# A change to a kernel

A Trainium2 kernel in raw Bass. Each change is traced through the code before it is run; then its result is given, and at the end why.

## The inputs

The reference program's inputs, by name, type and shape:

~~~text
L0_attn_x: float32 [16, 256, 128]
L0_attn_W_qkv: float32 [384, 128]
L0_attn_W_out: float32 [128, 128]
L0_ffn_centroids: float32 [16, 128]
L0_ffn_expert_biases: float32 [16]
L0_ffn_Wr: float32 [16, 128, 128]
L0_ffn_br: float32 [16, 128]
L0_ffn_Ws: float32 [2, 128, 128]
L0_ffn_bs: float32 [2, 128]
L1_attn_ln_gamma: float32 [128]
L1_attn_ln_beta: float32 [128]
L1_attn_w_qkv: float32 [128, 3072]
L1_attn_w_out: float32 [1024, 128]
L1_ffn_w1_w: float32 [512, 128]
L1_ffn_w1_s: float32 [512]
L1_ffn_w2_w: float32 [512, 128]
L1_ffn_w2_s: float32 [512]
L1_ffn_h1_w: float32 [512, 512]
L1_ffn_h1_s: float32 [512]
L1_ffn_h2_w: float32 [512, 512]
L1_ffn_h2_s: float32 [512]
L1_ffn_w3_w: float32 [128, 512]
L1_ffn_w3_s: float32 [128]
~~~

## The kernel

This version passes the check below. Parts that the changes do not touch are left out, as marked.

~~~python
import concourse.bass as bass
from concourse import mybir
# ... lines 3 to 8 stand in the diff
    AX = mybir.AxisListType
    P = 128
    SEQS, LEN, E = x.shape
    T = LEN // P
    EPS = 1e-5
    LA_GROUPS, LA_PER_GROUP, LA_D = 4, 4, 8
    LA_HEADS = LA_GROUPS * LA_PER_GROUP
    EXPERTS, PER_BANK = 16, 4
    UNITS_B = T * EXPERTS // PER_BANK
    HEADS, D = 16, 64
    PAIRS = HEADS // 2
    INNER = HEADS * D
    BLK = 512
    BLOCKS = 3 * INNER // BLK
    HID_T = 512 // P
    LAYERS = 4
    CHUNKS = 4
    CHUNK = SEQS * T // CHUNKS
    LA, MOE, SA, FFN = range(LAYERS)
    ctx = ExitStack()
    with ctx:
        def sb(name, shape, dt=F32):
            return ctx.enter_context(nc.sbuf_tensor(name, shape, dt))
        def sem(name):
# ... lines 33 to 39 stand in the diff
        ve = sb("ve", [P, T])
        rstd = sb("rstd", [P, T])
        nhalf = sb("nhalf", [P, CHUNK])
        yn = sb("yn", [P, T, E])
        xa = sb("xa", [P, T, E])
        xn = sb("xn", [P, T, E])
# ... lines 46 to 49 left out
        sm = sb("sm", [P, LA_HEADS, LA_D + 1])
        iota = sb("iota", [P, EXPERTS])
        half = sb("half", [2, P])
        rope = sb("rope", [P, T, 2, 2, D])
# ... lines 54 to 61 stand in the diff
        bs = sb("bs", [2, E])
        gb = sb("gb", [P, 2])
        w_qkv = sb("w_qkv", [P, 3 * INNER])
        w_out = sb("w_out", [P, PAIRS, E])
        w1T = sb("w1T", [P, HID_T * P])
        w2T = sb("w2T", [P, HID_T * P])
        h1T = sb("h1T", [P, HID_T, HID_T * P])
        h2T = sb("h2T", [P, HID_T, HID_T * P])
        w3T = sb("w3T", [P, HID_T, E])
        fs = sb("fs", [P, 4, HID_T])
# ... lines 72 to 92 stand in the diff
        NT = Y[:, 256:256 + LEN]
        s_x = [sem(f"s_x{c}") for c in range(CHUNKS)]
        s_ident, s_const = sem("s_ident"), sem("s_const")
# ... lines 96 to 102 stand in the diff
        n_rstd = [sem(f"n_rstd{r}") for r in range(5)]
        n_yn = [sem(f"n_yn{r}") for r in range(5)]
        n_x = [sem(f"n_x{r}") for r in range(5)]
        n_xn = [sem(f"n_xn{r}") for r in range(5)]
        n_u = [sem(f"n_u{r}") for r in range(5)]
        n_tp = [sem(f"n_tp{r}") for r in range(5)]
        n_xnT = [sem(f"n_xnT{r}") for r in range(5)]
        v_chain = [sem(f"v_chain{r}") for r in range(5)]
        p_chain = [sem(f"p_chain{r}") for r in range(5)]
        def reached(count):
            return max(count, 0) if isinstance(count, int) else count
# ... lines 114 to 120 left out
        def i_is(i, *ns):
            return isinstance(i, int) and i in ns
        class Chain:
# ... lines 124 to 134 left out
            def end(self):
                assert self.k == self.n, (self.k, self.n)
# ... lines 137 to 149 left out
        def seq_cols(buf, i):
            return buf[:, bass.ds(i * LEN, LEN)] if not isinstance(i, int) else buf[:, i * LEN:(i + 1) * LEN]
        POST = [0, 1, 1, 1, 1]
        PRE = [1, 1, 2, 1, 0]
        ROUNDS = [a + b for a, b in zip(POST, PRE)]
        def norm_vector(dve, r, ch, y_of, y_count=1):
# ... lines 156 to 162 left out
            def post_stats(i, p):
                dve.wait_ge(y_ready[r - 1], (i + 1) * y_count)
# ... lines 165 to 182 left out
            def pre_apply(k):
                final = k == PRE[r] - 1
                def piece(i, p):
# ... lines 186 to 190 left out
                    for t in range(T):
                        src = tile_of(X, i, t).rearrange("p a e -> p (a e)") if k == 0 else xa[:, t, :]
                        ins = nc.vector.tensor_scalar((xn if final else xa)[:, t, :], src, mv[:, t, 0:1],
                                                      rstd[:, t:t + 1], ALU.subtract, ALU.mult)
# ... lines 195 to 199 left out
            pieces = [post_stats, post_apply] if POST[r] else []
            for k in range(PRE[r]):
                pieces += [pre_stats(k), pre_apply(k)]
            return pieces
        def norm_marks(r):
            return T * ROUNDS[r] + (T if PRE[r] == 2 else 0)
        def norm_pool(pool, r, i, k):
# ... lines 207 to 214 left out
            if k == ROUNDS[r] - 1 and r == 1:
                pool.wait_ge(n_xn[r], i + 1)
                nc.gpsimd.tensor_copy(seq_tiles(U, i), xn[:, :, :]).then_inc(n_u[r], 1)
# ... lines 218 to 223 left out
        def norm_scalar(act, r, i, NT=NT):
            act.wait_ge(n_tp[r], i + 1)
            if r == 2:
                ins = nc.scalar.activation(seq_cols(XnT, i), NT, ACT.Identity, bias=gb[:, 1:2], scale=gb[:, 0:1])
            else:
                ins = nc.scalar.activation(seq_cols(XnT, i), NT, ACT.Copy)
            ins.then_inc(n_xnT[r], 1)
        def layer_begins(eng, l):
            eng.wait_ge(n_xnT[l], SEQS)
# ... lines 233 to 242 stand in the diff
        qk = carve(2, BLK)
# ... lines 244 to 250 stand in the diff
        den = carve(T * LA_HEADS)
        rden = carve(T * LA_HEADS)
        o = carve(T, E)
# ... lines 254 to 256 left out
        STB = TB[:, 256:256 + LA_HEADS * VA]
        SC = bank[4:8]
        N = NB[:, 0:T * LA_HEADS * VA]
        NH = N.rearrange("p (h c) -> p h c", c=VA)
        a_neg, a_exp, a_feat, a_qb, a_kb, a_va = (
            sem(n) for n in ("a_neg", "a_exp", "a_feat", "a_qb", "a_kb", "a_va"))
        a_s, a_m = sem("a_s"), sem("a_m")
        a_kt, a_ktok, a_sg, a_state = (sem(n) for n in ("a_kt", "a_ktok", "a_sg", "a_state"))
        a_nd, a_den, a_rden, a_o, a_ot, a_oT = (
            sem(n) for n in ("a_nd", "a_den", "a_rden", "a_o", "a_ot", "a_oT"))
        G4 = LA_GROUPS
        UNITS_A = 2 * LA_GROUPS
        def la_qk_tensor(pe, i, p):
            pe.wait_ge(x_ready[LA], i + 1)
            pe.wait_ge(a_feat, reached(i))
            nc.tensor.matmul(QKB[:, 0:LEN], la_qkv[:, 0:E], xT[:, p, :], start=True, stop=True)
            nc.tensor.matmul(QKB[:, LEN:2 * LEN], la_qkv[:, E:2 * E], xT[:, p, :], start=True, stop=True)\
                .then_inc(a_qk, 1)
        def la_v_tensor(pe, i, p):
            pe.wait_ge(x_ready[LA], i + 1)
            pe.wait_ge(a_state, reached(i))
            for t in range(T):
                ins = nc.tensor.matmul(TB[:, t * E:(t + 1) * E], xT[:, p, t * P:(t + 1) * P],
                                       la_qkv[:, 2 * E:3 * E], start=True, stop=True)
            ins.then_inc(a_v, 1)
        def la_feat_vector(dve, i, p, part):
            if part == 0:
# ... lines 284 to 295 left out
        def la_v_scalar(act, i, p):
            act.wait_ge(a_v, i + 1)
# ... lines 298 to 319 left out
        def la_mask_vector(dve, i, g, t):
# ... lines 321 to 324 left out
            nc.vector.tensor_tensor(at[:, u % 4, :, :], SC[u % 4][:, :].rearrange("p (j l) -> p j l", j=LA_PER_GROUP),
                                    tri4, ALU.mult).then_inc(a_m, 1)
# ... lines 327 to 331 left out
        def la_ktok_scalar(act, i):
            act.wait_ge(a_kt, i + 1)
            act.wait_ge(a_sg, reached(i))
            nc.scalar.activation(ktok, KTB, ACT.Copy).then_inc(a_ktok, 1)
        def la_state_tensor(pe, i, p):
            pe.wait_ge(a_ktok, i + 1)
            nc.tensor.matmul(STB, ktok, va[:, p, 0, :], start=True, stop=True).then_inc(a_sg, 1)
# ... lines 339 to 378 left out
        def la_turn_scalar(act, i):
            act.wait_ge(a_ot, i + 1)
            act.wait_ge(y_ready[LA], reached(i))
            nc.scalar.activation(oT, TB[:, 0:LEN], ACT.Copy).then_inc(a_oT, 1)
        def la_out_tensor(pe, i):
# ... lines 384 to 387 left out
            ins.then_inc(y_ready[LA], 1)
# ... lines 389 to 394 left out
        z_chain, z_stats, z_ve, z_rstd, z_xn, z_tp, z_xnT = (
            sem(n) for n in ("z_chain", "z_stats", "z_ve", "z_rstd", "z_xn", "z_tp", "z_xnT"))
# ... lines 397 to 406 left out
        def first_apply_vector(dve, c):
# ... lines 408 to 410 left out
            for k in range(CHUNK):
                ins = nc.vector.tensor_scalar(zxn[:, c % 2, k, :], X[:, c * CHUNK + k, :],
                                              zmv[:, c % 2, k, 0:1], zrstd[:, c % 2, k:k + 1],
                                              ALU.subtract, ALU.mult)
# ... lines 415 to 431 left out
        def first_turn_scalar(act, c):
            act.wait_ge(z_tp, c + 1)
            for k in range(2):
                ins = nc.scalar.activation(XnT[:, (2 * c + k) * BLK:(2 * c + k + 1) * BLK],
# ... lines 436 to 442 stand in the diff
        nm = carve(T)
        ez = carve(T, EXPERTS)
# ... lines 445 to 448 left out
        oh = carve(2, T, EXPERTS)
        gates = carve(2, T, EXPERTS)
        gT = carve(2, LEN)[0:EXPERTS, :, :]
# ... lines 452 to 458 stand in the diff
            return XB[(p * (UNITS_B - T) + (b - 1) * T + t) % 4] if b else XB0[t]
        b_z, b_nm, b_e, b_g, b_gt, b_gs, b_sh, b_acc = (
            sem(n) for n in ("b_z", "b_nm", "b_e", "b_g", "b_gt", "b_gs", "b_sh", "b_acc"))
        y_ready[MOE] = b_acc
        b_x = sem("b_x")
        b_tmp, b_pair, b_tsum = sem("b_tmp"), sem("b_pair"), sem("b_tsum")
        ACCS = 1 + EXPERTS - PER_BANK + 1
        def added(i, e, t):
            return (i * ACCS + 1 + e - PER_BANK) * T + t + 1
        def moe_router_tensor(pe, i, p):
            pe.wait_ge(x_ready[MOE], i + 1)
            pe.wait_ge(b_gs, reached(i))
            for t in range(T):
                ins = nc.tensor.matmul(RB[:, t * EXPERTS:(t + 1) * EXPERTS], xT[:, p, t * P:(t + 1) * P],
                                       centT[:, :], start=True, stop=True)
            ins.then_inc(b_z, 1)
        def moe_gates_tensor(pe, i, p):
            pe.wait_ge(b_g, i + 1)
            for t in range(T):
                ins = nc.tensor.transpose(RB[0:EXPERTS, 256 + t * P:256 + (t + 1) * P], gates[:, p, t, :],
# ... lines 479 to 481 left out
        def moe_router_vector(dve, ch, i, p, part):
            if part == 0:
                dve.wait_ge(b_z, i + 1)
                bias = ebias[:, :].rearrange("p (o e) -> p o e", o=1).to_broadcast([P, T, EXPERTS])
                dve.wait_ge(b_e, reached(i))
                ch.mark(nc.vector.tensor_tensor(zr, RB[:, 0:T * EXPERTS].rearrange("p (t e) -> p t e", t=T),
# ... lines 488 to 492 left out
                nc.vector.tensor_scalar(nm, t8[:, :, 0], -1.0, None, ALU.mult).then_inc(b_nm, 1)
                for t in range(T):
                    ch.mark(nc.vector.max_index(ix8[:, t, :], t8[:, t, :], zr[:, t, :]))
                ch.need()
                ch.mark(nc.vector.tensor_copy(ixf, ix8[:, :, 0:2]))
# ... lines 498 to 520 left out
        def moe_gates_scalar(act, i, p):
            act.wait_ge(b_gt, i + 1)
            act.wait_ge(b_sh, reached(i - 1))
            nc.scalar.activation(gT[:, p, :], RB[0:EXPERTS, 256:256 + LEN], ACT.Copy).then_inc(b_gs, 1)
# ... lines 525 to 534 left out
        def moe_unit_tensor(pe, i, p, u):
# ... lines 536 to 541 left out
            ins = nc.tensor.matmul(unit_bank(p, b, t)[:, :], xT[:, p, t * P:(t + 1) * P],
                                   WrT[:, b * BLK:(b + 1) * BLK], start=True, stop=True)
            ins.then_inc(b_x, 1)
        def moe_start_vector(dve, i, p):
            dve.wait_ge(b_sh, i + 1)
            for t in range(T):
                nc.vector.tensor_tensor(acc[:, p, t, :], SHB[:, t * E:(t + 1) * E],
                                        tile_of(U, i, t).rearrange("p a e -> p (a e)"), ALU.add)\
                    .then_inc(b_acc, 1)
        def moe_units_vector(dve, i, p, b, half_):
            if half_ == 0:
                for t in range(T):
                    dve.wait_ge(b_x, i * UNITS_B + b * T + t + 1)
            for k in range(half_ * PER_BANK // 2, (half_ + 1) * PER_BANK // 2):
                e = b * PER_BANK + k
                for t in range(T):
                    dve.wait_ge(b_acc, reached(added(i, e - 1, t)))
                    ins = nc.vector.scalar_tensor_tensor(
                        acc[:, p, t, :], unit_bank(p, b, t)[:, k * E:(k + 1) * E], gates[:, p, t, e:e + 1],
                        acc[:, p, t, :], ALU.mult, ALU.add)
                    ins.then_inc(b_acc, 1)
        def moe_block_scalar(act, i, p):
            for t in range(T):
                act.wait_ge(b_x, i * UNITS_B + t + 1)
                if t == 0:
                    act.wait_ge(b_tsum, reached(i))
                for e in range(PER_BANK):
                    ins = nc.scalar.activation(tmp[:, t, e, :], XB0[t][:, e * E:(e + 1) * E], ACT.Copy,
# ... lines 570 to 578 left out
        def moe_end_vector(dve, i, p):
            dve.wait_ge(b_tsum, i + 1)
            dve.wait_ge(b_acc, (i + 1) * T * ACCS - T)
# ... lines 582 to 588 stand in the diff
        pr = carve(2, T, LEN)
        pn = carve(2, T, LEN)
        pT = carve(2, T, LEN)
        oTs = carve(2, PAIRS, LEN)
        rc = carve(2, BLK)
        rs_ = carve(2, BLK)
        rq = carve(2, BLK)
        nmax = carve(HEADS, T)
        psum_ = carve(HEADS, T)
        prec = carve(HEADS, T)
# ... lines 599 to 604 stand in the diff
        c_mul = sem("c_mul")
        c_rope = sem("c_rope")
        slots = [[] for _ in range(HEADS)]
        for t in range(T):
            for b in range(BLOCKS):
                slots[t * BLOCKS + b].append(("rope" if b < 4 else "v", t, b))
                if b < 4:
                    slots[t * BLOCKS + b + 3].append(("turn", t, b))
        order = [u for s in slots for u in s]
        JUNITS = len(order)
        place = {u: k for k, u in enumerate(order)}
        ROPES, TURNS = 4 * T, JUNITS - 4 * T
# ... lines 617 to 622 stand in the diff
            bank_ = JB[k % 2]
            if order[(k - 2) % JUNITS][0] == "rope":
                pe.wait_ge(c_jv, reached(i * ROPES + jcount(k - 1, ("rope",))))
            else:
                pe.wait_ge(c_js, reached(i * TURNS + jcount(k - 1, ("v", "turn"))))
            if kind == "turn":
                pe.wait_ge(c_rope, i * ROPES + 4 * t + b + 1)
                for q in range(4):
                    ins = nc.tensor.transpose(bank_[:, q * P:(q + 1) * P], rq[:, b % 2, q * P:(q + 1) * P],
# ... lines 632 to 640 stand in the diff
            if kind != "rope":
                return
            k = place[unit]
            ru = 4 * t + b
            dve.wait_ge(c_junit, i * JUNITS + k + 1)
            dve.wait_ge(c_rope, reached(i * ROPES + ru - 1))
            src = JB[k % 2][:, :].rearrange("p (h s d) -> p h s d", s=2, d=D // 2)
            def table(m):
                return rope[:, t, b // 2, m, :].rearrange("p (o s d) -> p o s d", o=1, s=2)\
                    .to_broadcast([P, BLK // D, 2, D // 2])
            dst = [a[:, b % 2, :].rearrange("p (h s d) -> p h s d", s=2, d=D // 2) for a in (rc, rs_)]
            nc.vector.tensor_tensor(dst[0], src, table(0), ALU.mult)
            nc.vector.tensor_tensor(dst[1], src[:, :, ::-1, :], table(1), ALU.mult).then_inc(c_jv, 1)
        def sa_unit_pool(pool, i, p, unit):
# ... lines 655 to 659 left out
            before = ("turn", t, b - 2) if b >= 2 else ("turn", (t - 1) % T, b + 2)
            back = 0 if b >= 2 or t > 0 else 1
            pool.wait_ge(c_junit, reached((i - back) * JUNITS + place[before] + 1))
            nc.gpsimd.tensor_tensor(rq[:, b % 2, :], rc[:, b % 2, :], rs_[:, b % 2, :], ALU.add)\
                .then_inc(c_rope, 1)
        def sa_unit_scalar(act, i, p, unit):
# ... lines 666 to 668 left out
            k = place[unit]
            act.wait_ge(c_junit, i * JUNITS + k + 1)
            bank_ = JB[k % 2]
            if kind == "v":
                dst = V[:, p, t, (b - 4) * BLK:(b - 3) * BLK]
                src = bank_[:, :]
            else:
                dst = (QT if b < 2 else KT)[:, p, 4 * (b % 2):4 * (b % 2) + 4, t * P:(t + 1) * P]
                src = bank_[:, :].rearrange("p (q l) -> p q l", q=4)
            nc.scalar.activation(dst, src, ACT.Copy).then_inc(c_js, 1)
        def sa_scores_tensor(pe, i, p, h):
            n = i * HEADS + h
# ... lines 681 to 703 left out
        def sa_norm_vector(dve, i, h):
# ... lines 705 to 709 left out
            for t in range(T):
                ins = nc.vector.tensor_scalar(pn[:, h % 2, t, :], pr[:, h % 2, t, :], prec[:, h, t:t + 1], None,
                                              ALU.mult)
            ins.then_inc(c_pn, 1)
        def sa_turn_tensor(pe, i, h):
            n = i * HEADS + h
# ... lines 716 to 722 left out
        def sa_turn_scalar(act, i, h):
            n = i * HEADS + h
            act.wait_ge(c_t, n + 1)
            act.wait_ge(c_v, reached(n - 1))
            nc.scalar.activation(pT[:, h % 2, :, :], PB[h % 2][:, :].rearrange("p (t q) -> p t q", t=T), ACT.Copy)\
                .then_inc(c_pte, 1)
        def sa_pv_tensor(pe, i, p, h):
            n = i * HEADS + h
            pe.wait_ge(c_pte, n + 1)
            if h % 2 == 0:
                pe.wait_ge(c_oe, reached(i * PAIRS + h // 2))
            rows = slice(D * (h % 2), D * (h % 2) + D)
# ... lines 735 to 738 left out
        def sa_pv_scalar(act, i, p, h):
            act.wait_ge(c_v, i * HEADS + h + 1)
            act.wait_ge(y_ready[SA], reached(i - 1))
            nc.scalar.activation(oTs[:, p, h // 2, :], OB[:, 0:LEN], ACT.Copy).then_inc(c_oe, 1)
        def sa_out_tensor(pe, i, p):
            pe.wait_ge(c_oe, (i + 1) * PAIRS)
            pe.wait_ge(n_xnT[3], reached(i))
            for t in range(T):
                for q in range(PAIRS):
                    ins = nc.tensor.matmul(Yt[:, t, :], oTs[:, p, q, t * P:(t + 1) * P], w_out[:, q, :],
                                           start=(q == 0), stop=(q == PAIRS - 1))
            ins.then_inc(y_ready[SA], 1)
        NORM_LAG, TURN_LAG, PV_LAG = 1, 2, 3
# ... lines 752 to 767 stand in the diff
        GB, UB = (bank[1], bank[3]), (bank[2], bank[4])
# ... lines 769 to 783 stand in the diff
                act.wait_ge(d_g, 2 * i + m + 1)
                act.wait_ge(d_gg, reached(2 * (i - 1) + m + 1))
                for k in range(2):
                    ob = 2 * m + k
# ... lines 788 to 794 stand in the diff
                nc.vector.scalar_tensor_tensor(gg[:, m, :, :].rearrange("p k l -> p (k l)"),
                                               tg[:, m, :, :].rearrange("p k l -> p (k l)"), 1.0, GB[m][:, :],
# ... lines 797 to 819 stand in the diff
            xv = x.rearrange("b (t p) e -> p (b t) e", p=P)
            ov = out.rearrange("b (t p) e -> p (b t) e", p=P)
            for c in range(CHUNKS):
                part = slice(c * CHUNK, (c + 1) * CHUNK)
                sp.dma_start(X[:, part, :], xv[:, part, :]).then_inc(s_x[c], 16)
# ... lines 825 to 829 left out
            sp.dma_start(la_qkv[:, :], w["L0_attn_W_qkv"]).then_inc(s_w[LA], 16)
            sp.dma_start(la_out[:, :], w["L0_attn_W_out"]).then_inc(s_w[LA], 16)
            for dst, src in ((centT[:, :], w["L0_ffn_centroids"]), (WrT[:, :], w["L0_ffn_Wr"]),
                             (br[:, :], w["L0_ffn_br"]), (WsT[:, :, :], w["L0_ffn_Ws"]), (bs[:, :], w["L0_ffn_bs"]),
                             (ebias[:, :], w["L0_ffn_expert_biases"].to_broadcast([P, EXPERTS]))):
                sp.dma_start(dst, src).then_inc(s_w[MOE], 16)
            for dst, src in ((gb[:, 0:1], w["L1_attn_ln_gamma"]), (gb[:, 1:2], w["L1_attn_ln_beta"]),
                             (w_qkv[:, :], w["L1_attn_w_qkv"]),
                             (w_out[:, :, :], w["L1_attn_w_out"].rearrange("(q p) e -> p q e", p=P))):
                sp.dma_start(dst, src).then_inc(s_w[SA], 16)
            for dst, src in ((w1T[:, :], w["L1_ffn_w1_w"]), (w2T[:, :], w["L1_ffn_w2_w"]),
                             (h1T[:, :, :], w["L1_ffn_h1_w"].rearrange("(k p) o -> p k o", p=P)),
                             (h2T[:, :, :], w["L1_ffn_h2_w"].rearrange("(k p) o -> p k o", p=P)),
                             (w3T[:, :, :], w["L1_ffn_w3_w"].rearrange("(k p) o -> p k o", p=P)),
                             (fs[:, :, :], w["L1_ffn_scales"]),
                             (s3[:, :], w["L1_ffn_w3_s"].to_broadcast([P, E]))):
                sp.dma_start(dst, src).then_inc(s_w[FFN], 16)
# ... lines 847 to 851 left out
        def _(pool):
# ... lines 853 to 857 left out
            pool_xT(pool, LA, 0, 0)
            pool_xT(pool, LA, 1, 1)
            def la_step(i, p):
                if not i_is(i, 0, 1):
                    norm_pool(pool, 1, i - LA_LAG, 0)
                if i_is(i, 0):
# ... lines 864 to 869 stand in the diff
            for i in range(SEQS - LA_LAG, SEQS):
                for k in range(ROUNDS[1]):
                    norm_pool(pool, 1, i, k)
            layer_begins(pool, MOE)
            pool_xT(pool, MOE, 0, 0)
            pool_xT(pool, MOE, 1, 1)
            def moe_step(i, p):
                moe_block_pool(pool, i)
                for k in range(ROUNDS[2]):
                    if k == ROUNDS[2] - 1 and not i_is(i, SEQS - 2, SEQS - 1):
                        pool_xT(pool, MOE, i + 2, p)
                    if not i_is(i, 0):
                        norm_pool(pool, 2, i - 1, k)
            over_sequences(pool, moe_step)
# ... lines 884 to 896 stand in the diff
                            sa_unit_pool(pool, i + 1, 1 - p, u)
                    if h in SA_ROUND_SLOTS and not (i_is(i, 0)):
                        norm_pool(pool, 3, i - 1, SA_ROUND_SLOTS.index(h))
            over_sequences(pool, sa_step)
# ... lines 901 to 910 stand in the diff
            norm_pool(pool, 4, SEQS - 1, 0)
        @block.vector
        def _(dve):
            chains = [Chain(dve, v_chain[r], n) for r, n in enumerate(
                (norm_marks(0), norm_marks(1), norm_marks(2), norm_marks(3), norm_marks(4)))]
            def run_piece(r, pieces, k, i, p):
                ch = chains[r]
                if k == 0:
                    ch.begin(i)
# ... lines 920 to 926 stand in the diff
                    first_stats_vector(dve, c + 1)
                first_apply_vector(dve, c)
            dve.wait_ge(s_const, 16 * 7)
            for part in range(2):
                la_feat_vector(dve, 0, 0, part)
            n1 = norm_vector(dve, 1, chains[1], lambda p: Yt)
            def la_step(i, p):
                more, live = not i_is(i, SEQS - 1, SEQS), not i_is(i, SEQS)
                for g in range(LA_GROUPS):
# ... lines 936 to 941 left out
                    if g == 1 and more:
                        la_feat_vector(dve, i + 1, 1 - p, 0)
                    if not i_is(i, 0, 1):
                        run_piece(1, n1, g, i - LA_LAG, p)
                    if live:
                        la_mask_vector(dve, i, g, 1)
                    if g == 2 and more:
# ... lines 949 to 951 left out
            for k in range(len(n1)):
                run_piece(1, n1, k, SEQS - 1, 1)
            layer_begins(dve, MOE)
            dve.wait_ge(s_w[MOE], 16 * 6)
            nc.vector.tensor_tensor(Wsh[:, :], WsT[:, 0, :], WsT[:, 1, :], ALU.add).then_inc(s_wsh, 1)
            dve.wait_ge(s_wsh, 1)
            nc.vector.tensor_scalar(Wsh[:, :], Wsh[:, :], 0.5, None, ALU.mult).then_inc(s_wsh, 1)
            rch = Chain(dve, b_rch, MOE_ROUTER_MARKS)
            rch.begin(0)
            for part in range(2):
                moe_router_vector(dve, rch, 0, 0, part)
            rch.end()
            n2 = norm_vector(dve, 2, chains[2], lambda p: acc[:, p, :, :], T * ACCS)
            def moe_step(i, p):
                moe_start_vector(dve, i, p)
                for slot, works in enumerate(MOE_SLOTS):
                    moe_units_vector(dve, i, p, 1 + slot // 2, slot % 2)
                    for what, part in works:
                        if what == "norm" and not i_is(i, 0):
                            run_piece(2, n2, part, i - 1, 1 - p)
                        if what == "router" and not i_is(i, SEQS - 1):
                            if part == 0:
                                rch.begin(i + 1)
                            moe_router_vector(dve, rch, i + 1, 1 - p, part)
                moe_end_vector(dve, i, p)
            over_sequences(dve, moe_step)
# ... lines 978 to 985 stand in the diff
                if at:
                    sa_norm_vector(dve, at[0], at[2])
                if not i_is(i, SEQS):
                    sa_max_vector(dve, i, h)
            def sa_step(i, p):
                for h in range(HEADS):
                    sa_slot(i, p, h)
# ... lines 993 to 998 stand in the diff
            for h in range(SA_DRAIN):
                sa_slot(SEQS, 0, h)
            for k in range(len(n3)):
                run_piece(3, n3, k, SEQS - 1, 1)
            layer_begins(dve, FFN)
            dve.wait_ge(s_w[FFN], 16 * 7)
            nc.vector.tensor_scalar(s1h[:, :], fs[:, 0, :], 0.5, None, ALU.mult).then_inc(s_fs, 1)
# ... lines 1006 to 1025 stand in the diff
        def _(act):
            for c in range(CHUNKS):
                first_turn_scalar(act, c)
            act.wait_ge(s_va, 1)
# ... lines 1030 to 1033 left out
            def la_step(i, p):
                more = not i_is(i, SEQS - 1, SEQS)
                if more:
# ... lines 1037 to 1040 left out
                if more:
# ... lines 1042 to 1044 left out
                if more:
# ... lines 1046 to 1049 left out
            layer_begins(act, MOE)
            act.wait_ge(s_w[SA], 16 * 4)
# ... lines 1052 to 1065 left out
            layer_begins(act, SA)
            for u in order:
# ... lines 1068 to 1080 left out
            def sa_step(i, p):
                for h in range(HEADS):
# ... lines 1083 to 1085 left out
            over_sequences(act, sa_step)
            for h in range(SA_DRAIN):
                sa_slot(SEQS, 0, h)
# ... lines 1089 to 1095 stand in the diff
                    for k in range(2):
                        ob = 2 * m + k
                        ins = nc.scalar.activation(dst[:, ob, :], HB[m][:, k * LEN:(k + 1) * LEN], ACT.Gelu,
# ... lines 1099 to 1105 stand in the diff
                act.wait_ge(d_y, reached(i))
                gelu(i, 1, f2, d_m2, d_a2)
            over_sequences(act, ffn_step)
        @block.tensor
        def _(pe):
# ... lines 1111 to 1114 left out
            pe.wait_ge(s_w[LA], 32)
# ... lines 1116 to 1118 left out
            def la_step(i, p):
                more, live = not i_is(i, SEQS - 1, SEQS), not i_is(i, SEQS)
                for g in range(LA_GROUPS):
# ... lines 1122 to 1132 left out
                    if g == 0 and more:
                        la_qk_tensor(pe, i + 1, 1 - p)
                    if g == 1 and more:
# ... lines 1136 to 1138 left out
                if more:
# ... lines 1140 to 1146 left out
            layer_begins(pe, MOE)
            pe.wait_ge(s_w[MOE], 16 * 6)
# ... lines 1149 to 1157 left out
            def moe_step(i, p):
                more = not i_is(i, SEQS - 1)
                if more:
# ... lines 1161 to 1165 left out
                if more:
# ... lines 1167 to 1171 left out
            over_sequences(pe, moe_step, 4)
            norm_tensor(pe, 2, SEQS - 2)
# ... lines 1174 to 1179 stand in the diff
                if not i_is(i, SEQS):
                    sa_scores_tensor(pe, i, p, h)
# ... lines 1182 to 1192 left out
            def sa_step(i, p):
                for h in range(HEADS):
# ... lines 1195 to 1198 left out
            for h in range(SA_DRAIN):
                sa_slot(SEQS, 0, h)
# ... lines 1201 to 1222 stand in the diff
    "L0_ffn_centroids": lambda a: a.T,
    "L0_ffn_expert_biases": lambda a: a[None, :],
    "L0_ffn_Wr": lambda a: a.transpose(2, 0, 1).reshape(a.shape[2], -1),
# ... lines 1226 to 1239 left out
def _constants(np):
# ... lines 1241 to 1250 left out
    c["half"] = np.full((2, 128), 0.5, f)
# ... lines 1252 to 1260 left out
def kernel(**inputs):
# ... lines 1262 to 1276 left out
    shape = inputs["L0_attn_x"].shape
# ... lines 1278 to 1281 left out
~~~

## The check

Each version is built for the chip and then run in the instruction-level simulator with its race detector on. The run must end, and the outputs must be finite and agree with the reference within bounds. A version can fail by a data race, a semaphore race, a deadlock, NaN or inf, wrong values, a read of memory that it has not written, or a refusal by the build. The simulator fills memory that was never written with NaN and refuses most reads of bytes that still belong to an earlier tile. The race detector takes semaphore waits and drains, with what follows from them, as order. Queue order serves between TensorE's matmuls and transposes, except in the row-tile case below; on another engine it does not order a compute instruction's write after an earlier compute instruction's read, whatever the distance. It also counts as data races, when nothing orders them, two engines on one PSUM bank and 32-partition quadrant, reads included; two matmuls from different row tiles of one tiling mode into one bank and quadrant; and two Pool instructions in which different Q7 cores both read or both write the same 16 partitions, the cores being counted from each operand's start partition. A wait on an engine's compute instruction covers its earlier compute instructions. Most reads of SBUF or PSUM bytes last written under another tensor's name are refused, padding included.

## Change 1, to the kernel above

~~~diff
--- before.py
+++ after.py
@@ -3,6 +3,7 @@
 from contextlib import ExitStack
 def block_kernel(nc, x, w, const, out):
     F32 = mybir.dt.float32
+    F32R = mybir.dt.float32r
     U32 = mybir.dt.uint32
     ALU = mybir.AluOpType
     ACT = mybir.ActivationFunctionType
@@ -33,7 +34,6 @@
             return ctx.enter_context(nc.semaphore(name))
         X = sb("X", [P, SEQS * T, E])
         XnT = sb("XnT", [P, SEQS * LEN])
-        U = sb("U", [P, SEQS * T, E])
         xT = sb("xT", [P, 2, LEN])
         stat = sb("stat", [P, T, 6])
         mv = sb("mv", [P, T, 2])
@@ -54,8 +54,8 @@
         la_qkv = sb("la_qkv", [P, 3 * E])
         la_out = sb("la_out", [P, E])
         centT = sb("centT", [P, EXPERTS])
+        ix8 = sb("ix8", [P, T, 8], U32)
         ebias = sb("ebias", [P, EXPERTS])
-        WrT = sb("WrT", [P, EXPERTS * E])
         br = sb("br", [EXPERTS, E])
         WsT = sb("WsT", [P, 2, E])
         Wsh = sb("Wsh", [P, E])
@@ -72,21 +72,48 @@
         s1h = sb("s1h", [P, HID_T])
         s12 = sb("s12", [P, HID_T])
         s3 = sb("s3", [P, E])
-        WORK = 2 * (2 * PAIRS * LEN + T * INNER) + 3 * 2 * LEN * 2 + 2 * PAIRS * LEN + 6 * BLK + 8 * HEADS
-        work = sb("work", [P, WORK])
-        top = [0]
-        def carve(*shape):
-            n = 1
-            for s in shape:
-                n *= s
-            a = work[:, top[0]:top[0] + n]
-            top[0] += n
-            assert top[0] <= WORK
-            names = "abcde"[:len(shape)]
-            if len(shape) > 1:
-                a = a.rearrange(f"p ({' '.join(names)}) -> p {' '.join(names)}",
-                                **{c: s for c, s in zip(names, shape)})
-            return a
+        first_set, second_set, third_set = ExitStack(), ExitStack(), ExitStack()
+        def carver(work, size):
+            top = [0]
+            def carve(*shape):
+                n = 1
+                for s in shape:
+                    n *= s
+                a = work[:, top[0]:top[0] + n]
+                top[0] += n
+                assert top[0] <= size
+                names = "abcde"[:len(shape)]
+                if len(shape) > 1:
+                    a = a.rearrange(f"p ({' '.join(names)}) -> p {' '.join(names)}",
+                                    **{c: s for c, s in zip(names, shape)})
+                return a
+            return carve
+        FIRST = 11900
+        U = first_set.enter_context(nc.sbuf_tensor("U", [P, SEQS * T, E], F32))
+        WrT = first_set.enter_context(nc.sbuf_tensor("WrT", [P, EXPERTS * E], F32))
+        work = first_set.enter_context(nc.sbuf_tensor("work", [P, FIRST], F32))
+        first_set.close()
+        SECOND = 2 * (2 * PAIRS * LEN + T * INNER) + 3 * 2 * LEN * 2 + 2 * PAIRS * LEN + 6 * BLK + 8 * HEADS
+        assert SECOND >= SEQS * T * E + EXPERTS * E + FIRST
+        work2 = second_set.enter_context(nc.sbuf_tensor("work2", [P, SECOND], F32))
+        w_hi = second_set.enter_context(nc.sbuf_tensor("w_hi", [P, 3 * INNER], F32R))
+        w_lo = second_set.enter_context(nc.sbuf_tensor("w_lo", [P, 3 * INNER], F32R))
+        sx_hi = second_set.enter_context(nc.sbuf_tensor("sx_hi", [P, LEN], F32R))
+        sx_lo = second_set.enter_context(nc.sbuf_tensor("sx_lo", [P, LEN], F32R))
+        second_set.close()
+        THIRD = 2 * 2 * 2 * LEN + 3 * HID_T * LEN + 2 * T * E
+        work3 = third_set.enter_context(nc.sbuf_tensor("work3", [P, THIRD], F32))
+        def pair(name, *shape):
+            return [third_set.enter_context(nc.sbuf_tensor(f"{name}_{part}", [P, *shape], F32R))
+                    for part in ("hi", "lo")]
+        w1S, w2S = pair("w1", HID_T * P), pair("w2", HID_T * P)
+        h1S, h2S = pair("h1", HID_T, HID_T * P), pair("h2", HID_T, HID_T * P)
+        xS, hS, f1S = pair("fx", LEN), pair("fh", HID_T, LEN), pair("ff", HID_T, LEN)
+        third_set.close()
+        def split_product(out, a, b, start, stop):
+            for k, (x_, y_) in enumerate(((a[1], b[0]), (a[0], b[1]), (a[0], b[0]))):
+                ins = nc.tensor.matmul(out, x_, y_, start=start and k == 0, stop=stop and k == 2)
+            return ins
         bank = [ctx.enter_context(nc.psum_tensor(f"bank{b}", [P, BLK], F32)) for b in range(8)]
         Y = bank[0]
         Yt = Y[:, 0:T * E].rearrange("p (t e) -> p t e", t=T)
@@ -96,7 +123,7 @@
         s_w = [sem(f"s_w{l}") for l in range(LAYERS)]
         s_out = sem("s_out")
         s_nhalf, s_va, s_wsh, s_fs, b_rch = (sem(n) for n in ("s_nhalf", "s_va", "s_wsh", "s_fs", "b_rch"))
-        x_ready = [sem(f"x_ready{l}") for l in range(LAYERS)]
+        x_ready = [sem(f"x_ready{l}") for l in (LA, MOE)]
         a_qk, a_v = sem("a_qk"), sem("a_v")
         y_ready = [sem(f"y_ready{l}") for l in range(LAYERS)]
         n_stats = [sem(f"n_stats{r}") for r in range(5)]
@@ -233,10 +260,10 @@
             if l == 1:
                 eng.wait_ge(n_u[1], SEQS)
         def pool_xT(pool, l, i, p):
-            last_use, per_seq = ((a_v, 1), (b_x, UNITS_B), (c_junit, JUNITS), (d_u, 2))[l]
+            last_use, per_seq = ((a_v, 1), (b_x, UNITS_B))[l]
             pool.wait_ge(last_use, reached(per_seq * (i - 1)))
             nc.gpsimd.tensor_copy(xT[:, p, :], seq_cols(XnT, i)).then_inc(x_ready[l], 1)
-        top[0] = 0
+        carve = carver(work, FIRST)
         VA = LA_D + 1
         neg = carve(BLK)
         ex = carve(BLK)
@@ -244,7 +271,6 @@
         qblk = carve(2, LA_PER_GROUP, LEN)
         kblk = carve(2, LA_GROUPS, LEN)
         va = carve(2, T, LA_HEADS * VA)
-        va_all = work[:, top[0] - 2 * T * LA_HEADS * VA:top[0]]
         at = carve(4, LA_PER_GROUP, P)
         ktok = carve(P)
         state = carve(LA_HEADS * VA)
@@ -436,7 +462,7 @@
                                            ZB[2 * (c % 2) + k][:, :], ACT.Copy)
             ins.then_inc(z_xnT, 1)
         LA_LAG = 2
-        top[0] = 0
+        carve = carver(work, FIRST)
         zr = carve(T, EXPERTS)
         t8 = carve(T, 8)
         ixf = carve(T, 2)
@@ -452,7 +478,6 @@
         acc = carve(2, T, E)
         tmp = carve(T, PER_BANK, E)
         tsum = carve(T, E)
-        ix8 = sb("ix8", [P, T, 8], U32)
         RB, SHB = bank[1], bank[0]
         XB0, XB = bank[2:4], bank[4:8]
         def unit_bank(p, b, t):
@@ -582,7 +607,7 @@
             nc.vector.tensor_tensor(acc[:, p, :, :], acc[:, p, :, :], tsum, ALU.add).then_inc(b_acc, T)
         MOE_SLOTS = ((("norm", 0),), (("router", 0), ("norm", 1)), (("norm", 2),), (("router", 1), ("norm", 3)),
                      (("norm", 4),), (("norm", 5),))
-        top[0] = 0
+        carve = carver(work2, SECOND)
         QT = carve(2, PAIRS, LEN)
         KT = carve(2, PAIRS, LEN)
         V = carve(2, T, INNER)
@@ -599,6 +624,7 @@
         SB_, PB, OB, JB = bank[1:3], bank[3:5], bank[5], bank[6:8]
         c_s, c_max, c_exp, c_rec, c_pn, c_t, c_pte, c_v, c_oe = (
             sem(n) for n in ("c_s", "c_max", "c_exp", "c_rec", "c_pn", "c_t", "c_pte", "c_v", "c_oe"))
+        c_whi, c_w, c_xhi, c_x = (sem(n) for n in ("c_whi", "c_w", "c_xhi", "c_x"))
         c_junit = sem("c_junit")
         c_jv = sem("c_jv")
         c_js = sem("c_js")
@@ -617,6 +643,21 @@
         def jcount(k, kinds):
             whole = sum(u[0] in kinds for u in order)
             return (k // JUNITS) * whole + sum(u[0] in kinds for u in order[:k % JUNITS])
+        PROJECTIONS = T * BLOCKS
+        LAST_PROJECTION = max(place[u] for u in order if u[0] != "turn")
+        def sa_weights_pool(pool, part):
+            for b in range(BLOCKS):
+                c = slice(b * BLK, (b + 1) * BLK)
+                if part == 0:
+                    nc.gpsimd.tensor_copy(w_hi[:, c], w_qkv[:, c]).then_inc(c_whi, 1)
+                else:
+                    pool.wait_ge(c_whi, b + 1)
+                    nc.gpsimd.tensor_tensor(w_lo[:, c], w_qkv[:, c], w_hi[:, c], ALU.subtract).then_inc(c_w, 1)
+        def sa_input_vector(dve, i):
+            dve.wait_ge(c_junit, reached((i - 1) * JUNITS + LAST_PROJECTION + 1))
+            nc.vector.tensor_copy(sx_hi[:, :], seq_cols(XnT, i)).then_inc(c_xhi, 1)
+            dve.wait_ge(c_xhi, i + 1)
+            nc.vector.tensor_tensor(sx_lo[:, :], seq_cols(XnT, i), sx_hi[:, :], ALU.subtract).then_inc(c_x, 1)
         def sa_unit_tensor(pe, i, p, unit):
             kind, t, b = unit
             k = place[unit]
@@ -632,9 +673,10 @@
                                               ident[:, :])
             else:
                 if k == 0:
-                    pe.wait_ge(x_ready[SA], i + 1)
-                ins = nc.tensor.matmul(bank_[:, :], xT[:, p, t * P:(t + 1) * P], w_qkv[:, b * BLK:(b + 1) * BLK],
-                                       start=True, stop=True)
+                    pe.wait_ge(c_x, i + 1)
+                tokens, columns = slice(t * P, (t + 1) * P), slice(b * BLK, (b + 1) * BLK)
+                ins = split_product(bank_[:, :], (sx_hi[:, tokens], sx_lo[:, tokens]),
+                                    (w_hi[:, columns], w_lo[:, columns]), True, True)
             ins.then_inc(c_junit, 1)
         def sa_unit_vector(dve, i, p, unit):
             kind, t, b = unit
@@ -752,16 +794,17 @@
         SA_OUT_SLOT = 4
         SA_PIECE_SLOTS = (5, 7, 9, 11)
         SA_ROUND_SLOTS = (5, 9)
+        SA_INPUT_SLOT = 13
         SA_NORM_SLOT = 14
         SA_DRAIN = SA_OUT_SLOT + 1
         def lagged(i, p, h, lag):
             if h >= lag:
                 return None if i_is(i, SEQS) else (i, p, h - lag)
             return None if i_is(i, 0) else (i - 1, 1 - p, h - lag + HEADS)
-        top[0] = 0
+        carve = carver(work3, THIRD)
         tg = carve(2, 2, LEN)
         gg = carve(2, 2, LEN)
-        hT = carve(2, HID_T, LEN)
+        hT = carve(HID_T, LEN)
         f1 = carve(HID_T, LEN)
         f2 = carve(HID_T, LEN)
         yf = carve(2, T, E)
@@ -769,15 +812,39 @@
         HB = bank[5:7]
         d_g, d_u, d_tanh, d_gg, d_h, d_m1, d_a1, d_m2, d_a2, d_y = (
             sem(n) for n in ("d_g", "d_u", "d_tanh", "d_gg", "d_h", "d_m1", "d_a1", "d_m2", "d_a2", "d_y"))
-        def ffn_in_tensor(pe, i, p):
-            pe.wait_ge(x_ready[FFN], i + 1)
+        d_whi, d_w, d_xhi, d_x, d_hhi, d_hs, d_fhi, d_fs = (
+            sem(n) for n in ("d_whi", "d_w", "d_xhi", "d_x", "d_hhi", "d_hs", "d_fhi", "d_fs"))
+        ffn_weights = [(w1T[:, :], w1S[0][:, :], w1S[1][:, :]), (w2T[:, :], w2S[0][:, :], w2S[1][:, :])]
+        for full, parts in ((h1T, h1S), (h2T, h2S)):
+            ffn_weights += [(full[:, k, :], parts[0][:, k, :], parts[1][:, k, :]) for k in range(HID_T)]
+        def ffn_weights_scalar(act, pieces):
+            for k in pieces:
+                nc.scalar.activation(ffn_weights[k][1], ffn_weights[k][0], ACT.Copy).then_inc(d_whi, 1)
+        def ffn_weights_vector(dve, pieces):
+            for k in pieces:
+                full, hi, lo = ffn_weights[k]
+                dve.wait_ge(d_whi, k + 1)
+                nc.vector.tensor_tensor(lo, full, hi, ALU.subtract).then_inc(d_w, 1)
+        def ffn_input_vector(dve, i):
+            dve.wait_ge(d_u, reached(2 * i))
+            nc.vector.tensor_copy(xS[0][:, :], seq_cols(XnT, i)).then_inc(d_xhi, 1)
+            dve.wait_ge(d_xhi, i + 1)
+            nc.vector.tensor_tensor(xS[1][:, :], seq_cols(XnT, i), xS[0][:, :], ALU.subtract).then_inc(d_x, 1)
+        def ffn_split_vector(dve, i, m, full, parts, hi_done, done):
+            b = slice(2 * m, 2 * m + 2)
+            nc.vector.tensor_copy(parts[0][:, b, :], full[:, b, :]).then_inc(hi_done, 1)
+            dve.wait_ge(hi_done, 2 * i + m + 1)
+            nc.vector.tensor_tensor(parts[1][:, b, :], full[:, b, :], parts[0][:, b, :], ALU.subtract)\
+                .then_inc(done, 1)
+        def ffn_in_tensor(pe, i):
+            pe.wait_ge(d_x, i + 1)
             for m in range(2):
-                for banks, wT, done, empty in ((GB, w1T, d_g, d_gg), (UB, w2T, d_u, d_h)):
+                for banks, wS, done, empty in ((GB, w1S, d_g, d_gg), (UB, w2S, d_u, d_h)):
                     pe.wait_ge(empty, reached(2 * (i - 1) + m + 1))
                     for k in range(2):
-                        ob = 2 * m + k
-                        ins = nc.tensor.matmul(banks[m][:, k * LEN:(k + 1) * LEN], wT[:, ob * P:(ob + 1) * P],
-                                               xT[:, p, :], start=True, stop=True)
+                        o = slice((2 * m + k) * P, (2 * m + k + 1) * P)
+                        ins = split_product(banks[m][:, k * LEN:(k + 1) * LEN], (wS[0][:, o], wS[1][:, o]),
+                                            (xS[0][:, :], xS[1][:, :]), True, True)
                     ins.then_inc(done, 1)
         def ffn_in_scalar(act, i):
             for m in range(2):
@@ -788,7 +855,7 @@
                     ins = nc.scalar.activation(tg[:, m, k, :], GB[m][:, k * LEN:(k + 1) * LEN], ACT.Tanh,
                                                scale=s1h[:, ob:ob + 1])
                 ins.then_inc(d_tanh, 1)
-        def ffn_in_vector(dve, i, p):
+        def ffn_in_vector(dve, i):
             for m in range(2):
                 dve.wait_ge(d_tanh, 2 * i + m + 1)
                 dve.wait_ge(d_h, reached(2 * (i - 1) + m + 1))
@@ -797,23 +864,38 @@
                                                ALU.add, ALU.mult).then_inc(d_gg, 1)
                 dve.wait_ge(d_gg, 2 * i + m + 1)
                 dve.wait_ge(d_u, 2 * i + m + 1)
-                if m == 0:
-                    dve.wait_ge(d_m1, reached(2 * (i - 1)))
+                dve.wait_ge(d_hs, reached(2 * (i - 1) + m + 1))
                 for k in range(2):
                     ob = 2 * m + k
-                    ins = nc.vector.scalar_tensor_tensor(hT[:, p, ob, :], UB[m][:, k * LEN:(k + 1) * LEN],
+                    ins = nc.vector.scalar_tensor_tensor(hT[:, ob, :], UB[m][:, k * LEN:(k + 1) * LEN],
                                                          s12[:, ob:ob + 1], gg[:, m, k, :], ALU.mult, ALU.mult)
                 ins.then_inc(d_h, 1)
-        def ffn_product(pe, src, wT, written, emptied, base):
+                dve.wait_ge(d_h, 2 * i + m + 1)
+                if m == 0:
+                    dve.wait_ge(d_m1, reached(2 * i))
+                ffn_split_vector(dve, i, m, hT, hS, d_hhi, d_hs)
+        def ffn_product(pe, src, wS, written, emptied, base):
             for m in range(2):
                 pe.wait_ge(emptied, reached(base + m + 1))
                 for k in range(2):
-                    ob = 2 * m + k
+                    o = slice((2 * m + k) * P, (2 * m + k + 1) * P)
                     for kb in range(HID_T):
-                        ins = nc.tensor.matmul(HB[m][:, k * LEN:(k + 1) * LEN],
-                                               wT[:, kb, ob * P:(ob + 1) * P], src[:, kb, :],
-                                               start=(kb == 0), stop=(kb == HID_T - 1))
+                        ins = split_product(HB[m][:, k * LEN:(k + 1) * LEN], (wS[0][:, kb, o], wS[1][:, kb, o]),
+                                            (src[0][:, kb, :], src[1][:, kb, :]), kb == 0, kb == HID_T - 1)
                 ins.then_inc(written, 1)
+        def ffn_out_tensor(pe, i):
+            pe.wait_ge(d_a2, 2 * (i + 1))
+            pe.wait_ge(y_ready[FFN], reached(i))
+            for t in range(T):
+                for kb in range(HID_T):
+                    ins = nc.tensor.matmul(Yt[:, t, :], f2[:, kb, t * P:(t + 1) * P], w3T[:, kb, :],
+                                           start=(kb == 0), stop=(kb == HID_T - 1))
+            ins.then_inc(d_y, 1)
+        def ffn_out_vector(dve, i, p):
+            dve.wait_ge(d_y, i + 1)
+            nc.vector.tensor_tensor(yf[:, p, :, :], Yt,
+                                    s3[:, :].rearrange("p (o e) -> p o e", o=1).to_broadcast([P, T, E]), ALU.mult)\
+                .then_inc(y_ready[FFN], 1)
         block = ctx.enter_context(nc.Block())
         @block.sync
         def _(sp):
@@ -864,6 +946,9 @@
                     pool.wait_ge(z_xnT, CHUNKS)
                 if not i_is(i, SEQS - 2, SEQS - 1):
                     pool_xT(pool, LA, i + 2, p)
+                if i_is(i, 0, 1):
+                    pool.wait_ge(s_w[SA], 16 * 4)
+                    sa_weights_pool(pool, i)
                 if not i_is(i, 0, 1):
                     norm_pool(pool, 1, i - LA_LAG, 1)
             over_sequences(pool, la_step, 4)
@@ -884,13 +969,10 @@
             for k in range(ROUNDS[2]):
                 norm_pool(pool, 2, SEQS - 1, k)
             layer_begins(pool, SA)
-            pool_xT(pool, SA, 0, 0)
             for u in order:
                 sa_unit_pool(pool, 0, 0, u)
             def sa_step(i, p):
                 more = not (i_is(i, SEQS - 1))
-                if more:
-                    pool_xT(pool, SA, i + 1, 1 - p)
                 for h in range(HEADS):
                     if more:
                         for u in slots[h]:
@@ -901,10 +983,7 @@
             for k in range(ROUNDS[3]):
                 norm_pool(pool, 3, SEQS - 1, k)
             layer_begins(pool, FFN)
-            pool_xT(pool, FFN, 0, 0)
             def ffn_step(i, p):
-                if not (i_is(i, SEQS - 1)):
-                    pool_xT(pool, FFN, i + 1, 1 - p)
                 if not (i_is(i, 0)):
                     norm_pool(pool, 4, i - 1, 0)
             over_sequences(pool, ffn_step)
@@ -920,7 +999,7 @@
                 pieces[k](i, p)
                 if k == len(pieces) - 1:
                     ch.end()
-            nc.vector.memset(va_all, 1.0).then_inc(s_va, 1)
+            nc.vector.memset(va.rearrange("p a t c -> p (a t c)"), 1.0).then_inc(s_va, 1)
             first_stats_vector(dve, 0)
             for c in range(CHUNKS):
                 if c < CHUNKS - 1:
@@ -978,8 +1057,10 @@
             for k in range(len(n2)):
                 run_piece(2, n2, k, SEQS - 1, 1)
             layer_begins(dve, SA)
+            sa_input_vector(dve, 0)
             for u in order:
                 sa_unit_vector(dve, 0, 0, u)
+            sa_input_vector(dve, 1)
             n3 = norm_vector(dve, 3, chains[3], lambda p: Yt)
             def sa_slot(i, p, h):
                 at = lagged(i, p, h, NORM_LAG)
@@ -993,6 +1074,8 @@
                     if not i_is(i, SEQS - 1):
                         for u in slots[h]:
                             sa_unit_vector(dve, i + 1, 1 - p, u)
+                    if h == SA_INPUT_SLOT and not i_is(i, SEQS - 2, SEQS - 1):
+                        sa_input_vector(dve, i + 2)
                     if h in SA_PIECE_SLOTS and not i_is(i, 0):
                         run_piece(3, n3, SA_PIECE_SLOTS.index(h), i - 1, 1 - p)
             over_sequences(dve, sa_step)
@@ -1006,20 +1089,29 @@
             dve.wait_ge(s_fs, 1)
             nc.vector.tensor_tensor(s12[:, :], s1h[:, :], fs[:, 1, :], ALU.mult).then_inc(s_fs, 1)
             dve.wait_ge(s_fs, 2)
-            ffn_in_vector(dve, 0, 0)
+            ffn_input_vector(dve, 0)
+            ffn_weights_vector(dve, range(2 + HID_T))
+            ffn_in_vector(dve, 0)
+            ffn_weights_vector(dve, range(2 + HID_T, 2 + 2 * HID_T))
             n4 = norm_vector(dve, 4, chains[4], lambda p: yf[:, p, :, :])
             def ffn_step(i, p):
-                if not (i_is(i, 0)):
-                    for k in range(len(n4)):
-                        run_piece(4, n4, k, i - 1, 1 - p)
-                if not (i_is(i, SEQS - 1)):
-                    ffn_in_vector(dve, i + 1, 1 - p)
-                dve.wait_ge(d_y, i + 1)
-                nc.vector.tensor_tensor(
-                    yf[:, p, :, :], Yt,
-                    s3[:, :].rearrange("p (o e) -> p o e", o=1).to_broadcast([P, T, E]), ALU.mult)\
-                    .then_inc(y_ready[FFN], 1)
+                more, behind = not i_is(i, SEQS - 1), not i_is(i, 0)
+                if more:
+                    ffn_input_vector(dve, i + 1)
+                for m in range(2):
+                    dve.wait_ge(d_a1, 2 * i + m + 1)
+                    if m == 0:
+                        dve.wait_ge(d_m2, reached(2 * i))
+                    ffn_split_vector(dve, i, m, f1, f1S, d_fhi, d_fs)
+                if behind:
+                    ffn_out_vector(dve, i - 1, 1 - p)
+                    run_piece(4, n4, 0, i - 1, 1 - p)
+                if more:
+                    ffn_in_vector(dve, i + 1)
+                if behind:
+                    run_piece(4, n4, 1, i - 1, 1 - p)
             over_sequences(dve, ffn_step)
+            ffn_out_vector(dve, SEQS - 1, 1)
             for k in range(len(n4)):
                 run_piece(4, n4, k, SEQS - 1, 1)
         @block.scalar
@@ -1089,7 +1181,10 @@
             norm_scalar(act, 3, SEQS - 1)
             layer_begins(act, FFN)
             act.wait_ge(s_fs, 2)
+            act.wait_ge(s_w[FFN], 16 * 7)
+            ffn_weights_scalar(act, range(2 + HID_T))
             ffn_in_scalar(act, 0)
+            ffn_weights_scalar(act, range(2 + HID_T, 2 + 2 * HID_T))
             def gelu(i, product, dst, written, done):
                 for m in range(2):
                     act.wait_ge(written, 2 * i + m + 1)
@@ -1099,7 +1194,7 @@
                                                    scale=fs[:, 2 + product, ob:ob + 1])
                     ins.then_inc(done, 1)
             def ffn_step(i, p):
-                act.wait_ge(d_m2, reached(2 * i))
+                act.wait_ge(d_fs, reached(2 * i))
                 gelu(i, 0, f1, d_m1, d_a1)
                 if not (i_is(i, SEQS - 1)):
                     ffn_in_scalar(act, i + 1)
@@ -1174,6 +1269,7 @@
             norm_tensor(pe, 2, SEQS - 1)
             layer_begins(pe, SA)
             pe.wait_ge(s_w[SA], 16 * 4)
+            pe.wait_ge(c_w, BLOCKS)
             for u in order:
                 sa_unit_tensor(pe, 0, 0, u)
             def sa_slot(i, p, h):
@@ -1201,22 +1297,20 @@
             norm_tensor(pe, 3, SEQS - 1)
             layer_begins(pe, FFN)
             pe.wait_ge(s_w[FFN], 16 * 7)
-            ffn_in_tensor(pe, 0, 0)
+            pe.wait_ge(d_w, 2)
+            ffn_in_tensor(pe, 0)
+            pe.wait_ge(d_w, 2 + 2 * HID_T)
             def ffn_step(i, p):
-                pe.wait_ge(d_h, 2 * (i + 1))
-                ffn_product(pe, hT[:, p, :, :], h1T, d_m1, d_a2, 2 * (i - 1))
-                if not (i_is(i, SEQS - 1)):
-                    ffn_in_tensor(pe, i + 1, 1 - p)
-                pe.wait_ge(d_a1, 2 * (i + 1))
-                ffn_product(pe, f1, h2T, d_m2, d_a1, 2 * i)
-                pe.wait_ge(d_a2, 2 * (i + 1))
-                pe.wait_ge(y_ready[FFN], reached(i))
-                for t in range(T):
-                    for kb in range(HID_T):
-                        ins = nc.tensor.matmul(Yt[:, t, :], f2[:, kb, t * P:(t + 1) * P], w3T[:, kb, :],
-                                               start=(kb == 0), stop=(kb == HID_T - 1))
-                ins.then_inc(d_y, 1)
+                pe.wait_ge(d_hs, 2 * (i + 1))
+                ffn_product(pe, hS, h1S, d_m1, d_a2, 2 * (i - 1))
+                if not i_is(i, 0):
+                    ffn_out_tensor(pe, i - 1)
+                if not i_is(i, SEQS - 1):
+                    ffn_in_tensor(pe, i + 1)
+                pe.wait_ge(d_fs, 2 * (i + 1))
+                ffn_product(pe, f1S, h2S, d_m2, d_a1, 2 * i)
             over_sequences(pe, ffn_step)
+            ffn_out_tensor(pe, SEQS - 1)
 _WEIGHTS = {
     "L0_attn_W_qkv": lambda a: a.T,
     "L0_attn_W_out": lambda a: a.T,
~~~

### Trace

1. Hunks in order.
- F32R is added. U and WrT move into `first_set`, and `ix8` is allocated earlier.
- `work` becomes three sets closed one after another: first (U, WrT, work), second (work2, w_hi, w_lo, sx_hi, sx_lo) and third (work3 and the FFN pairs). `split_product` is added.
- `x_ready` keeps two entries and `pool_xT` two layers. The `va` memset goes through a rearrange.
- SA gets `sa_weights_pool`, `sa_input_vector`, c_whi, c_w, c_xhi, c_x and slot 13.
- FFN: `hT` loses its double buffer. Splits of weights, input, h and f1 are added with eight d_ semaphores, and the output product moves one step later.
- Queues: Pool loses the SA and FFN `pool_xT` calls; Pool, DVE, ACT and PE get the new calls.

2. Sizes. `first_turn_scalar` writes blocks 2c+k for c=0..3, so XnT is 8*512 = 4096 columns, LEN=256 and SEQS=16. T=2, E=128, INNER=1024.
- SECOND = 2*(4096+2048)+3072+4096+3072+128 = 22656. Its carves: QT, KT, V 12288; pr, pn, pT 3072; oTs 4096; rc, rs_, rq 3072; statistics 96; total 22624.
- First set: 4096+2048+11900 = 18044, so the assert holds.
- THIRD = 2048+3072+512 = 5632, and its carves are 1024*5+512 = 5632. The pairs add 1024+1024+4096+4096+512+2048+2048 = 14848, giving 20480.
- w_hi starts 22656 floats in, beyond both other sets.

3. Does FIRST hold the LA carves? Visible: 512+512+1024+2048+2048+576+2048+128+144+32+32+256 = 9360. oT and the z buffers (zxn is 2*8*128 = 2048) have their lines left out; with oT 256 and small statistics the estimate is near 11830, below 11900. MOE carves are far smaller. No printed line contradicts the assert.

4. SBUF total. The second set is (22656+6144+512)*4 = 117248 bytes. X and XnT take 32768. FFN full weights take 22528, w_qkv and w_out 16384. The rest (xT, yn, xa, xn, rope, la_qkv, small tables) is about 15 KB. The sum is near 204000 against about 212992 usable by the Trainium skill's SBUF page, so roughly 9 KB stays free.

5. Early writes to second-set memory. At LA steps 0 and 1 Pool waits `s_w[SA], 16 * 4`, writes w_hi block by block, then waits `c_whi, b + 1` before each subtraction. Could w_hi hit live first-set bytes? Step 2 puts it past them. The final PE wait `c_w, BLOCKS` is 6, and c_w comes from Pool after all six w_hi copies. Both halves are written under their own names.

6. First to second set. The first work2 writes (rc, rs_, QT, KT, V, rq) follow `layer_begins(eng, SA)`, which waits `n_xnT[2] >= 16`. That count requires round-2 normalisation of sequence 15, which needs its complete acc. acc requires the matmuls on WrT, the U addition, the tmp sums and the gates. So the newly overlapped U and WrT reads lie before it too.

7. SA input. `order` has 12 projections and 8 turns, JUNITS=20. In slot 11 the turn (1,2) precedes v(1,5), and turn (1,3) stands in slot 12, so LAST_PROJECTION = 18.
- Sequence 0: wait clamps to 0; c_x=1.
- Sequence 1: waits c_junit >= 19, met in PE's prologue; c_x=2.
- Step i, slot 13, writes sequence i+2 after c_junit >= 20(i+1)+19. PE reaches that at slot 11 of the same step, before needing c_x=i+3 at the next step's slot 0. For i=13 this gives sequence 15; 14 and 15 skip.
Is the rewrite of sx_hi ordered after DVE's own earlier subtraction read? That read precedes c_x, PE waits c_x before unit 0, and DVE waits PE's c_junit. Yes.

8. XnT in SA. Round 3 writes sequence i-1 during step i, while DVE reads i+2. The old read of i-1 reaches ACT through c_x, the projections, y_ready and n_tp. Ordered.

9. Second to third set. ACT's first pair write follows `layer_begins(act, FFN)`, n_xnT[3] >= 16. The last oTs reads increment y_ready[SA]; pr, pn, pT, nmax and rq feed those products or earlier PE instructions. A stale read under the old name would be refused, but tg, gg, hT, f1, f2, yf and all pairs are each filled before use.

10. FFN weights. ACT waits `s_w[FFN]`, writes pieces 0..5, tanh for sequence 0, then 6..9. DVE splits the input first, then 0..5, `ffn_in_vector(dve, 0)`, then 6..9. PE needs d_w=2 and d_x=1 to start, then d_w=10. Could `ffn_in_vector` block the last weights? It needs d_g, d_tanh and d_u, all produced before PE's wait for 10. No cycle.

11. FFN reuse, m=0,1.
- xS: `d_u, reached(2 * i)` covers all input products of i-1; it also covers DVE's own read through d_x.
- hT: `d_hs` >= 2(i-1)+m+1 covers both split reads.
- hS: d_m1 >= 2i covers product one of i-1.
- f1: ACT waits d_fs >= 2i. f1S: DVE waits d_m2 >= 2i.
- f2: ACT waits d_y >= i, meaning output product i-1 has read it.
- HB: d_a2 before product one, d_a1 before product two.
- Yt: PE waits y_ready for the previous output. GB and UB stay guarded by d_gg and d_h.

12. Deadlock test at step 5. PE: product one (d_hs 12), output 4 (d_a2 10, y_ready 4), input 6, then d_fs 12. DVE: input 6 (d_u 12, from PE step 4), f1 splits (d_a1 11, 12), output 4 (d_y 5), input vector 6 (d_tanh 13). ACT: gelu one, tanh 6, d_y 5, gelu two. Every wait points to earlier work. Step 0 omits output; after step 15 output 15 needs d_a2=32, which ACT supplies, and DVE finishes.

13. yf parity: the output of i-1 rewrites the buffer of i-3, read by DVE in step i-2. d_y=i depends on product two of i-1, which depends on d_fs=2i from DVE splits in step i-1, after that read. Closed.

14. Arithmetic. `split_product` adds lo*hi, hi*lo and hi*hi; only the lo*lo term is dropped. `start` holds only at kb=0, k=0. By the PSUM page of the Trainium skill a start clears bits, not data, so the second half-bank's start does not spoil the finished first half. Both operands are F32R with matching shapes, outputs are at most 512 fp32, and all SBUF inputs start at partition 0. The Trainium skill does not say how F32R rounds; the residual is formed from the stored hi, so a rounding on write is compensated.

15. Weighing. The riskiest new access is the one-buffered sx_hi rewrite, closed by `c_junit` >= (i-1)*20+19; next is the address reuse, closed by `layer_begins`. Remaining doubt lies in unprinted carves and F32R handling. The forecast is a pass.

Verdict before the run: it passes the check (chance of passing: 82 in 100).

### Result

The version passed the check.

## Why change 1 passed

A near version read memory that it had not written, or went out of bounds:

~~~text
RuntimeError: Attempt to read data for sbuf tensor U (id: 45) accessed memory that's potentially conflicting with
  - ix8 (line 32, 
~~~

From that version to this one:

~~~diff
--- before.py
+++ after.py
@@ -55,4 +55,5 @@
         la_out = sb("la_out", [P, E])
         centT = sb("centT", [P, EXPERTS])
+        ix8 = sb("ix8", [P, T, 8], U32)
         ebias = sb("ebias", [P, EXPERTS])
         br = sb("br", [EXPERTS, E])
@@ -478,5 +479,4 @@
         tmp = carve(T, PER_BANK, E)
         tsum = carve(T, E)
-        ix8 = sb("ix8", [P, T, 8], U32)
         RB, SHB = bank[1], bank[0]
         XB0, XB = bank[2:4], bank[4:8]
~~~

The risk is an SBUF tensor allocated after the three sets. `first_set.close()`, `second_set.close()` and `third_set.close()` release their addresses, so a later `sb(...)` takes space from the start of that region, where `U` is the first tensor of the first set. `U` is still live through MOE: `moe_start_vector` adds `tile_of(U, i, t)`.

In the near version `ix8 = sb("ix8", [P, T, 8], U32)` stood after `tsum = carve(T, E)`, below the closes. Its 16 words (64 bytes per partition) therefore fell on `U`, and `max_index` writes them. The message names the pair: a read of `U` conflicting with `ix8`. It does not name the reading instruction; likely it is the add in `moe_start_vector`.

The passing version allocates `ix8` before `ebias`, ahead of the sets and under the outer `ctx`, so nothing in the sets shares its bytes. In the kernel before the change the late line was harmless: `U`, `WrT` and `work` were all held until the end, so no address had been released. The deciding rule comes from the code (a closed set gives its addresses back) and from the message and the check's text (most reads of bytes last written under another tensor's name are refused). Reuse between the sets is separated by `layer_begins`.

On a chip. No chip run of this version is shown, and a pass in the simulator leaves that open.

The trace in hindsight. The forecast was right. Steps 6 and 9, which order the first set before the second and the second before the third, carried most of the verdict, with step 7 for the single `sx_hi`. Recounted: SECOND 22656, third set 5632 + 14848 = 20480, `LAST_PROJECTION` 18.

The gap is `ix8`. Step 1 says "`ix8` is allocated earlier", and no later step asks why or where a late allocation would land, which is exactly what the near version got wrong.

Step 3 rested on an estimate of "near 11830" that included carves left out, and step 4 on "about 15 KB" for small tables. The build and run settle that both fit, and settle the doubt of step 14 about the F32R split for the simulator only.

To carry over. When tensors move into allocation sets that are closed early so that their addresses can be reused, check every allocation made after the closes: it takes addresses from the released region and may fall on a tensor of a set that is still in use.
